# A change to a kernel

A Trainium2 kernel in raw Bass for eight cores. Each change is traced through the code before it is run; then its result is given, and at the end why.

## The inputs

From the reference program:

~~~python
kernel_name = 'mk_seq_preln_d2_jaxref_r8_b1bc8b'
~~~

The reference program's inputs, by name, type and shape, before any split over the cores:

~~~text
L0_attn_x: float32 [8, 256, 128]
L0_attn_Wqkv: float32 [128, 384]
L0_attn_Wproj: float32 [128, 128]
L0_attn_cascade_w: float32 [15]
L0_ffn_w1_w: float32 [512, 128]
L0_ffn_w1_s: float32 [512]
L0_ffn_w2_w: float32 [512, 128]
L0_ffn_w2_s: float32 [512]
L0_ffn_h1_w: float32 [512, 512]
L0_ffn_h1_s: float32 [512]
L0_ffn_h2_w: float32 [512, 512]
L0_ffn_h2_s: float32 [512]
L0_ffn_w3_w: float32 [128, 512]
L0_ffn_w3_s: float32 [128]
L1_attn_W_q: float32 [128, 128]
L1_attn_W_k: float32 [128, 128]
L1_attn_W_v: float32 [128, 128]
L1_attn_W_o: float32 [128, 128]
L1_attn_R: float32 [8, 16]
L1_ffn_gate_w: float32 [128, 8]
L1_ffn_gate_b: float32 [8]
L1_ffn_w1: float32 [8, 128, 512]
L1_ffn_w3: float32 [8, 128, 512]
L1_ffn_w2: float32 [8, 512, 128]
~~~

## The kernel

This version passes the check below. Parts that the changes do not touch are left out, as marked.

~~~python
from contextlib import ExitStack
import numpy as np
import concourse.bass as bass
from concourse import mybir
ALU = mybir.AluOpType
ACT = mybir.ActivationFunctionType
F32 = mybir.dt.float32
BF16 = mybir.dt.bfloat16
I32 = mybir.dt.int32
AX = mybir.AxisListType
P = 128
NCORES, T, D = 8, 256, 128
TB = T // P
BANK = 512
H, HD = 16, 8
HID = 512
HT = HID // P
C, CP = 25, 32
TOP = 32
BITS = 16
ITERS = 10
HG = 4
NG = H // HG
# ... lines 24 to 31 left out
QK_AT = (CP, 2 * CP, 0, 0)
# ... lines 33 to 43 left out
class LayerNorm:
    def __init__(self, nc, r, turn, tp, idle, summed=None):
        self.nc, self.r, self.turn, self.tp, self.idle, self.summed = nc, r, turn, tp, idle, summed
        self.rows = [r.x[:, tb, :] if summed is None else summed[:, tb, 0:D] for tb in range(TB)]
    def vector(self, dve):
        nc, r, turn, sems = self.nc, self.r, self.turn, self.r.norm_sems
        twice, inverse, guess, deviation, root = (r.norm_small[:, i, :] for i in range(5))
        for tb in range(TB):
# ... lines 52 to 56 left out
        for tb in range(TB):
# ... lines 58 to 62 left out
        nc.vector.reciprocal(inverse, twice).then_inc(sems.inverted, 1)
        dve.wait_ge(sems.rooted, turn + 1)
        nc.vector.reciprocal(guess, deviation).then_inc(sems.guessed, 1)
        dve.wait_ge(sems.inverted, turn + 1)
        dve.wait_ge(sems.guessed, turn + 1)
        for tb in range(TB):
            nc.vector.tensor_scalar(root[:, tb:tb + 1], deviation[:, tb:tb + 1], inverse[:, tb:tb + 1], guess[:, tb:tb + 1],
                                    ALU.mult, ALU.add).then_inc(sems.refined, 1)
        for tb in range(TB):
# ... lines 72 to 80 left out
        for tb in range(TB):
            pe.wait_ge(sems.normed, TB * turn + tb + 1)
            nc.tensor.transpose(self.tp[:, tb, 0:P], r.xn[:, tb, :], r.ident[:]).then_inc(sems.turned, 1)
    def scalar(self, act):
# ... lines 85 to 88 left out
        nc.scalar.activation(r.norm_small[:, 3, :], r.norm_moments[:, :, 1], ACT.Sqrt, bias=r.eps[:, 0:1], scale=4.0).then_inc(sems.rooted, 1)
        nc.scalar.activation(r.norm_early[:, 1, :], r.eps[:], (ACT.Exp, ACT.Silu, ACT.Exp, ACT.Silu)[turn])
        if self.summed is not None:
            for tb in range(TB):
                act.wait_ge(sems.normed, TB * turn + tb + 1)
                nc.scalar.activation(r.x[:, tb, :], self.rows[tb], ACT.Copy)
        act.wait_ge(sems.turned, TB * turn + 1)
        nc.scalar.activation(r.xnT[:, 0:P], self.tp[:, 0, 0:P], ACT.Copy)
# ... lines 97 to 126 left out
def project_rotated(nc, r):
    with ExitStack() as ctx:
        def sem(name):
            return ctx.enter_context(nc.semaphore(f"p0_{name}"))
# ... lines 131 to 138 left out
        def _(pe):
# ... lines 140 to 144 left out
            for tb in range(TB):
                last = nc.tensor.matmul(pv[:, tb * D:(tb + 1) * D], r.xnT[:, tb * P:(tb + 1) * P], r.wqkv0[:, 2 * D:3 * D],
# ... lines 147 to 166 left out
        def _(act):
            act.wait_ge(values_ready, 1)
            nc.scalar.activation(r.v0[:].rearrange("p t d -> p (t d)"), pv[:, 0:TB * D], ACT.Copy)
def cascade_attention(nc, r, a):
    with ExitStack() as ctx:
        def sb(name, shape, dt=F32):
            return ctx.enter_context(nc.sbuf_tensor(f"ca_{name}", shape, dt))
        def sem(name):
            return ctx.enter_context(nc.semaphore(f"ca_{name}"))
# ... lines 176 to 187 left out
        attn = sb("attn", [P, TB, D])
        attnT = sb("attnT", [P, TB, P])
        ps = ctx.enter_context(nc.psum_tensor("ca_ps", [P, 2, BANK], F32))
        pb = ctx.enter_context(nc.psum_tensor("ca_pb", [P, BANK], F32))
        pt = ctx.enter_context(nc.psum_tensor("ca_pt", [P, 2, BANK], F32))
        po = ctx.enter_context(nc.psum_tensor("ca_po", [P, TB, H, HD], F32))
        pf = ctx.enter_context(nc.psum_tensor("ca_pf", [P, TB, BANK], F32))
        (scored, scores_copied, bias_ready, maxed, exped, inverted, mixed, turned, probT_copied, weighed,
         all_inverted, normed, attn_turned, attnT_copied) = (sem(n) for n in (
             "scored scores_copied bias_ready maxed exped inverted mixed turned probT_copied weighed "
             "all_inverted normed attn_turned attnT_copied").split())
        block = ctx.enter_context(nc.Block())
        norm = LayerNorm(nc, r, 1, pt, pb[:], pf)
        @block.sync
        def _(sp):
            load_rest(sp, r, a)
        @block.gpsimd
        def _(pool):
            mask_queries(nc, pool, r, EARLY, H)
# ... lines 207 to 213 stand in the diff
            pool.wait_ge(r.stacks_cleared, 3)
            nc.gpsimd.memset(r.v32[:, :, :, HD:HD + 1], 1.0)
            pool.wait_ge(r.ff_w_loaded, 16 * 10)
            nc.gpsimd.tensor_tensor(r.w3T[:], r.w3T[:], r.s3[:].unsqueeze(1).broadcast_to((P, HT, D)), ALU.mult)
        @block.tensor
        def _(pe):
            def score(h):
                pe.wait_ge(r.masked, h + 1)
                if h >= 2:
                    pe.wait_ge(scores_copied, h - 1)
                for tb in range(TB):
                    mine = slice(AT[tb].stop - P, AT[tb].stop)
                    nc.tensor.matmul(ps[:, h % 2, AT[tb]], r.queries[:, h, tb * P:(tb + 1) * P], r.kT[:, 0:KEYS[tb]],
                                     start=True, stop=False, skip_group_check=True)
                    last = nc.tensor.matmul(ps[:, h % 2, mine], r.ident_b[:], r.causal[:], start=False, stop=True,
                                            skip_group_check=True)
                last.then_inc(scored, 1)
            def bias(h):
                for n, tb in enumerate(ORDER):
                    pe.wait_ge(mixed, TB * (h - 1) + n + 1)
                    last = nc.tensor.matmul(pb[:, 0:KEYS[tb]], mix[:, (h - 1) % 2, tb:tb + 1].broadcast_to((P, P)),
                                            prob[:, (h - 1) % 2, AT[tb]], start=(n == 0), stop=(n == TB - 1),
                                            skip_group_check=True)
# ... lines 237 to 244 left out
            def weigh(h):
                pe.wait_ge(probT_copied, h + 1)
                own = slice(h * HD, (h + 1) * HD)
                nc.tensor.matmul(po[:, 0, h, :], probT[:, h % 2, 0:P], r.v0[:, 0, own], start=True, stop=True,
                                 skip_group_check=True)
                nc.tensor.matmul(po[:, 1, h, :], probT[:, h % 2, P:2 * P], r.v0[:, 0, own], start=True, stop=False,
                                 skip_group_check=True)
                nc.tensor.matmul(po[:, 1, h, :], probT[:, h % 2, 2 * P:3 * P], r.v0[:, 1, own], start=False, stop=True,
                                 skip_group_check=True).then_inc(weighed, 1)
# ... lines 254 to 270 left out
            for tb in range(TB):
                nc.tensor.matmul(pf[:, tb, 0:D], r.ident[:], r.x[:, tb, :], start=True, stop=False)
# ... lines 273 to 275 left out
            for tb in range(TB):
                pe.wait_ge(attnT_copied, tb + 1)
                nc.tensor.matmul(pf[:, tb, 0:D], attnT[:, tb, :], r.wo0[:], start=False, stop=True).then_inc(r.x_made, 1)
            norm.tensor(pe)
        @block.scalar
        def _(act):
            def copy_scores(h):
# ... lines 283 to 285 left out
                nc.scalar.activation(scores[:, h % 2, :], ps[:, h % 2, 0:P + T], ACT.Copy, scale=-1.0).then_inc(scores_copied, 1)
            def exps(h):
                for n, tb in enumerate(ORDER):
# ... lines 289 to 291 left out
                    nc.scalar.activation(prob[:, h % 2, AT[tb]], biased[:, h % 2, AT[tb]], ACT.Exp, scale=-1.0,
# ... lines 293 to 299 left out
            nc.scalar.activation(attnT[:, 0, :], pt[:, 0, 0:P], ACT.Copy).then_inc(attnT_copied, 1)
            norm.scalar(act)
        @block.vector
        def _(dve):
            def peak(h):
# ... lines 305 to 307 left out
                for tb in ORDER:
                    if h:
                        nc.vector.tensor_tensor_reduce(biased[:, h % 2, AT[tb]], scores[:, h % 2, AT[tb]], pb[:, 0:KEYS[tb]],
                                                       op0=ALU.add, op1=ALU.min, scale=1.0, scalar=2 * BIG,
# ... lines 312 to 315 left out
            def mixing(h):
                for n, tb in enumerate(ORDER):
                    dve.wait_ge(exped, TB * h + n + 1)
                    nc.vector.reciprocal(rden[:, h % 2, tb:tb + 1], den[:, tb, h:h + 1]).then_inc(inverted, 1)
                    dve.wait_ge(inverted, TB * h + n + 1)
# ... lines 321 to 335 left out
            nc.vector.reciprocal(rall[:], den[:]).then_inc(all_inverted, 1)
# ... lines 337 to 345 left out
def feed_forward(nc, r):
    with ExitStack() as ctx:
        def sb(name, shape, dt=F32):
            return ctx.enter_context(nc.sbuf_tensor(f"ff_{name}", shape, dt))
        def sem(name):
            return ctx.enter_context(nc.semaphore(f"ff_{name}"))
# ... lines 352 to 360 left out
        def _(pe):
            pe.wait_ge(r.ff_w_loaded, 16 * 10)
            for f in range(HT):
                own = slice(f * P, (f + 1) * P)
                nc.tensor.matmul(pu[:, f, 0:T], r.w1T[:, own], r.xnT[:], start=True, stop=True)
                nc.tensor.matmul(pu[:, f, T:2 * T], r.w2T[:, own], r.xnT[:], start=False, stop=True,
                                 skip_group_check=True).then_inc(up, 1)
# ... lines 368 to 381 left out
            for k in range(HT):
                pe.wait_ge(gelued, HT + k + 1)
                for tb in range(TB):
                    last = nc.tensor.matmul(po[:, tb, 0:D], hid[:, 2, k, tb * P:(tb + 1) * P], r.w3T[:, k, :],
# ... lines 386 to 390 left out
        def _(act):
            act.wait_ge(r.ff_w_loaded, 16 * 10)
            for f in range(HT):
# ... lines 394 to 396 left out
                nc.scalar.activation(gate[:, f % 2, :], pu[:, f, 0:T], ACT.Silu, scale=r.s1[:, f:f + 1]).then_inc(gated, 1)
            for layer in range(2):
                for f in range(HT):
                    act.wait_ge(summed, layer * HT + f + 1)
                    nc.scalar.activation(hid[:, layer + 1, f, :], ph[:, f % 2, 0:T], ACT.Gelu,
                                         scale=(r.sh1, r.sh2)[layer][:, f:f + 1]).then_inc(gelued, 1)
            norm.scalar(act)
        @block.vector
        def _(dve):
# ... lines 406 to 410 left out
            for tb in range(TB):
                dve.wait_ge(out_ready, tb + 1)
                nc.vector.tensor_tensor(r.x[:, tb, :], r.x[:, tb, :], po[:, tb, 0:D], ALU.add).then_inc(r.x_made, 1)
            norm.vector(dve)
def project_hashed(nc, r):
    with ExitStack() as ctx:
        def sem(name):
            return ctx.enter_context(nc.semaphore(f"p1_{name}"))
# ... lines 419 to 424 left out
        def _(pe):
            pe.wait_ge(r.attn1_w_loaded, 16 * 4)
            for s in range(2):
                nc.tensor.matmul(pp[:, s, 0:T], r.wqkv1[:, s * D:(s + 1) * D], r.xnT[:], start=True, stop=True).then_inc(projected, 1)
            pe.wait_ge(r.hash_loaded, 16 * H)
            pe.wait_ge(q_ready, 1)
            for tb in range(TB):
                nc.tensor.matmul(ph[:, tb, 0:H * BITS], r.q1T[:, tb * P:(tb + 1) * P], r.hash_rows[:], start=True,
# ... lines 433 to 435 left out
        def _(act):
            act.wait_ge(projected, 1)
            nc.scalar.activation(r.q1T[:], pp[:, 0, 0:T], ACT.Copy).then_inc(q_ready, 1)
        @block.vector
        def _(dve):
            dve.wait_ge(projected, 2)
            nc.vector.tensor_copy(r.k1T[:], pp[:, 1, 0:T])
            for tb in range(TB):
                dve.wait_ge(hashed, tb + 1)
                nc.vector.tensor_scalar(r.bits[:, tb, :, 0, :], ph[:, tb, 0:H * BITS].rearrange("p (h i) -> p h i", i=BITS),
                                        0.0, None, ALU.is_le).then_inc(signed, 1)
            for tb in range(TB):
                dve.wait_ge(signed, tb + 1)
                nc.vector.tensor_scalar(r.bits[:, tb, :, 1, :], r.bits[:, tb, :, 0, :], -1.0, 1.0, ALU.mult, ALU.add)
def clustered_attention(nc, r):
    with ExitStack() as ctx:
        def sb(name, shape, dt=F32):
            return ctx.enter_context(nc.sbuf_tensor(f"cl_{name}", shape, dt))
        def sem(name):
            return ctx.enter_context(nc.semaphore(f"cl_{name}"))
        def per_group(name):
            return [sem(f"{name}{g}") for g in range(NG)]
        rounds = ITERS + 1
        LAG = 2
# ... lines 460 to 466 stand in the diff
        parts = sb("parts", [P, 2, 3, T], BF16)
        W = HG * CP
        ROUNDS = TOP // 8
        GP = HG * TB
        GIVEN = HG * (HD + 1)
        cent_own = sb("cent_own", [P, H * CP])
        cl_size = sb("cl_size", [P, NG])
        cl_rsize = sb("cl_rsize", [P, NG])
        scale = sb("scale", [P, NG])
        top_logit = sb("top_logit", [P, NG, 2])
        total = sb("total", [P, NG, 2])
        ex = sb("ex", [P, NG, T])
        work = sb("work", [P, NG, T])
        best = sb("best", [P, NG, TOP])
        mass = sb("mass", [P, NG])
        base = sb("base", [P, NG, T])
        baseT = sb("baseT", [P, NG, T])
        labelT_f = sb("labelT_f", [P, NG, T])
        given = sb("given", [P, NG, HG, HD + 1])
        peak = sb("peak", [P, NG, GP])
        probT = sb("probT", [P, HG, TB, T])
        outT = sb("outT", [P, 2, T])
        rden = sb("rden", [P, TB, HG])
        factor = sb("factor", [P, TB, HG])
        picked = sb("picked", [P, TB, HG, HD])
        attn = sb("attn", [P, TB, D])
        attnT = sb("attnT", [P, TB, P])
        ps = ctx.enter_context(nc.psum_tensor("cl_ps", [P, 2, BANK], F32))
        pst = ctx.enter_context(nc.psum_tensor("cl_pst", [P, 2, BANK], F32))
        pm = ctx.enter_context(nc.psum_tensor("cl_pm", [P, NG, T], BF16))
        pw = ctx.enter_context(nc.psum_tensor("cl_pw", [P, TB, T], F32))
# ... lines 498 to 504 stand in the diff
        tokens_at = slice(3 * P, 3 * P + NG)
# ... lines 506 to 514 stand in the diff
         bars, far_bars, rows_moved) = (sem(n) for n in (
             "tallied summed cl_sized size_inverted scale_ready cent_ready labels_turned labelT_copied logits_ready peaked "
             "logit_maxed softmaxed total_inverted base_ready base_turned base_copied valued masked gave kept own_labels "
             "bars far_bars rows_moved").split())
        (scored, maxed, peak_split, parts_ready, turned, rows_ready, scoredT, exped, weighed, outT_copied, out_turned,
         den_inverted, factored, picked_ready, out_ready, featuresT, features_copied) = (sem(n) for n in (
             "scored maxed peak_split parts_ready turned rows_ready scoredT exped weighed outT_copied out_turned "
             "den_inverted factored picked_ready out_ready featuresT features_copied").split())
        taken, topped, massed, mass_given = (per_group(n) for n in ("taken", "topped", "massed", "mass_given"))
        final = len(steps) - NG
        block = ctx.enter_context(nc.Block())
        norm = LayerNorm(nc, r, 3, ps, po_bank[:], pst)
        @block.tensor
        def _(pe):
            def clear_counts():
                for b in range(2):
                    nc.tensor.matmul(ps[:, b, 0:2 * P], r.warm[:, 0:P], r.warm[:, 0:2 * P], start=True, stop=True)
            def count(n, g):
                if n >= NG:
# ... lines 534 to 540 stand in the diff
                        nc.tensor.matmul(ps[j * CP:(j + 1) * CP, n % 2, at],
# ... lines 542 to 557 stand in the diff
                pe.wait_ge(scaled, n + 1)
                if n >= len(steps) - 2:
                    pe.wait_ge(labelled, n - 1)
                for tb in range(TB):
                    last = nc.tensor.transpose(pst[:, n % 2, tb * P:(tb + 1) * P], far_rows[:, n % 2, tb * P:(tb + 1) * P], r.ident[:])
                last.then_inc(by_token, 1)
            def turn_bits():
                for tb in range(TB):
                    for g in range(NG):
                        last = nc.tensor.transpose(bits_at[tb][:, g, :],
                                                   r.bits[:, tb, g * HG:(g + 1) * HG, :, :].rearrange("p j e i -> p (j e i)"),
                                                   r.ident_b[:])
                    last.then_inc(bits_turned, 1)
            def project_by_tokens(i):
                third = (0, 2)[i]
                if i:
                    pe.wait_ge(q1_ready, 1)
                for tb in range(TB):
                    last = nc.tensor.matmul(po_bank[:, i * TB * D + tb * D:i * TB * D + (tb + 1) * D], r.xnT[:, tb * P:(tb + 1) * P],
                                            r.wqkv1[:, third * D:(third + 1) * D], start=True, stop=True)
                last.then_inc(by_tokens, 1)
            def sum_queries(g):
                for i in range(3):
                    for tb in range(TB):
                        last = nc.tensor.matmul(pn[:, g * W:(g + 1) * W], r.qtok[:, i, tb, :], group_labels(g, tb),
                                                start=(i == tb == 0), stop=(i == 2 and tb == TB - 1))
                last.then_inc(summed, 1)
            def tally(g):
                for tb in range(TB):
                    last = nc.tensor.matmul(ps[:, 0, tokens_at][:, g:g + 1], group_labels(g, tb), r.ones_b[:, 0:1],
                                            start=(tb == 0), stop=(tb == TB - 1), skip_group_check=True)
                last.then_inc(tallied, 1)
            def turn_labels(g):
                for tb in range(TB):
                    last = nc.tensor.transpose(pm[:, g, tb * P:(tb + 1) * P], group_labels(g, tb), r.ident_b[:])
                last.then_inc(labels_turned, 1)
# ... lines 594 to 600 stand in the diff
            def turn_base(g):
                pe.wait_ge(base_ready, g + 1)
                if g:
                    pe.wait_ge(kept, g)
                for t in range(TB):
                    last = nc.tensor.transpose(pbase[:, t * P:(t + 1) * P], base[:, g, t * P:(t + 1) * P], r.ident[:])
                last.then_inc(base_turned, 1)
            def value(g):
                pe.wait_ge(base_copied, g + 1)
                for t in range(TB):
                    last = nc.tensor.matmul(pbase[:, rest_at].rearrange("p (j d) -> p j d", d=HD), baseT[:, g, t * P:(t + 1) * P],
                                            r.v32[:, t, g * HG:(g + 1) * HG, 0:HD], start=(t == 0), stop=(t == TB - 1))
                last.then_inc(valued, 1)
            def give(g):
                pe.wait_ge(masked, g + 1)
                pe.wait_ge(mass_given[g], 1)
# ... lines 617 to 620 left out
            def score(h):
# ... lines 622 to 628 left out
                for tb in range(TB):
                    last = nc.tensor.matmul(ps[:, h % 2, tb * T:(tb + 1) * T], r.qs[:, h, tb * P:(tb + 1) * P], r.ks[:, h, :],
                                            start=True, stop=True)
                last.then_inc(scored, 1)
            def turn_parts(g):
# ... lines 634 to 636 left out
                for tb in range(TB):
                    last = nc.tensor.transpose(pm[:, 0, tb * P:(tb + 1) * P], group_labels(g, tb), r.ident_b[:])
# ... lines 639 to 650 left out
            def weigh(g, heads):
# ... lines 652 to 654 left out
                for kb in range(TB):
                    for j in heads:
                        last = nc.tensor.matmul(pw[j * CP:(j + 1) * CP, 0, :], r.v32[:, kb, g * HG + j, :], probT[:, j, kb, :],
                                                start=(kb == 0), stop=(kb == TB - 1), skip_group_check=True)
                last.then_inc(weighed, len(heads))
            def turn_out(g):
                pe.wait_ge(outT_copied, g + 1)
                if g:
                    pe.wait_ge(picked_ready, g)
                for tb in range(TB):
                    last = nc.tensor.transpose(po[:, tb, :, :].rearrange("p j c -> p (j c)"), outT[:, g % 2, tb * P:(tb + 1) * P],
                                               r.ident[:])
                last.then_inc(out_turned, 1)
            pe.wait_ge(r.masks_loaded, 16 * 4)
            clear_counts()
            for n, g in steps:
# ... lines 671 to 681 stand in the diff
                    project_by_tokens(1)
                if n == 8:
                    pe.wait_ge(v_ready, 1)
                if n >= 8:
# ... lines 686 to 692 stand in the diff
            pe.wait_ge(labelled, final + 1)
            sum_queries(0)
            tally(0)
            turn_distance(len(steps) - 2)
            logits(0)
            turn_distance(len(steps) - 1)
            turn_labels(0)
            pe.wait_ge(cl_sized, 1)
            for g in range(1, NG):
                pe.wait_ge(labelled, final + g + 1)
                sum_queries(g)
            for g in range(1, NG):
                tally(g)
            pe.wait_ge(labelT_copied, 1)
            for g in range(1, NG):
                turn_labels(g)
# ... lines 709 to 733 left out
            pe.wait_ge(softmaxed, NG)
# ... lines 735 to 770 left out
            scoreT(15)
            value(3)
            weigh(3, (0, 1))
            weigh(3, (2, 3))
            give(3)
            for tb in range(TB):
                nc.tensor.matmul(pst[:, tb, 0:D], r.ident[:], r.x[:, tb, :], start=True, stop=False)
            turn_out(NG - 1)
            keep_warm(nc, r, pw[:].rearrange("p b t -> p (b t)"), 5)
            for tb in range(TB):
                pe.wait_ge(out_ready, NG)
                nc.tensor.transpose(ps[:, tb, 0:P], attn[:, tb, :], r.ident[:]).then_inc(featuresT, 1)
            for tb in range(TB):
                pe.wait_ge(features_copied, TB)
                nc.tensor.matmul(pst[:, tb, 0:D], attnT[:, tb, :], r.wo1[:], start=False, stop=True).then_inc(r.x_made, 1)
            norm.tensor(pe)
        @block.scalar
# ... lines 788 to 798 stand in the diff
                act.wait_ge(logit_maxed, g + 1)
                nc.scalar.activation(ex[:, g, :], pl[g], ACT.Exp, bias=top_logit[:, g, 1:2], scale=scale[:, g:g + 1],
                                     accum_out=total[:, g, 0:1]).then_inc(softmaxed, 1)
            def finish(g):
                act.wait_ge(total_inverted, g + 1)
                act.wait_ge(topped[g], 1)
                nc.scalar.activation(base[:, g, :], work[:, g, :], ACT.Relu, scale=total[:, g, 1:2]).then_inc(base_ready, 1)
            def copy_labels(first, last):
                act.wait_ge(labels_turned, last)
                nc.scalar.activation(labelT_f[:, first:last, :], pm[:, first:last, :], ACT.Copy).then_inc(labelT_copied, 1)
            def copy_base(g):
                act.wait_ge(base_turned, g + 1)
                nc.scalar.activation(baseT[:, g, :], pbase[:, 0:T], ACT.Copy).then_inc(base_copied, 1)
            def keep(g):
                act.wait_ge(gave, g + 1)
                dst = r.base_out[:, :, g * HG:(g + 1) * HG, :].rearrange("p t j d -> p t (j d)")
                nc.scalar.activation(dst, pbase[:, given_at].rearrange("p (t n) -> p t n", t=TB), ACT.Copy).then_inc(kept, 1)
            def copy_rows(h):
                g, j = h // HG, h % HG
                act.wait_ge(turned, g + 1)
                own = slice(j * CP, (j + 1) * CP)
                nc.scalar.activation(r.qs[own, h, :], pm[own, 0, :], ACT.Copy).then_inc(rows_ready, 1)
            def raise_bars(g, heads):
                act.wait_ge(topped[g], 1)
                for j in heads:
                    own = slice(j * CP, j * CP + C)
                    nc.scalar.activation(r.ks[own, g * HG + j, :], work[own, g, :], ACT.Copy, scale=-BIG, bias=-BIG).then_inc(bars, 1)
            def exps(h):
# ... lines 827 to 829 left out
                nc.scalar.activation(probT[:, h % HG, :, :].rearrange("p b t -> p (b t)"), pst[:, h % 2, :], ACT.Exp, scale=SCALE).then_inc(exped, 1)
            def copy_out(g):
# ... lines 832 to 834 left out
                nc.scalar.activation(outT[:, g % 2, :], pw[:, 0, :], ACT.Copy).then_inc(outT_copied, 1)
            for n, g in steps:
                fill(n)
                if n < TB:
                    act.wait_ge(bits_turned, n + 1)
                    nc.scalar.activation(r.bitsT[:, :, n * P:(n + 1) * P], bits_at[n], ACT.Copy, scale=-1.0,
                                         bias=1.0).then_inc(bits_copied, 1)
                if n == LAG:
                    act.wait_ge(by_tokens, 1)
                    nc.scalar.activation(r.q1[:], po_bank[:, 0:TB * D], ACT.Copy).then_inc(q1_ready, 1)
                if n == LAG + 2:
                    act.wait_ge(by_tokens, 2)
                    nc.scalar.activation(r.v32[:, :, :, 0:HD],
                                         po_bank[:, TB * D:2 * TB * D].rearrange("p (t h d) -> p t h d", t=TB, h=H),
                                         ACT.Copy).then_inc(v_ready, 1)
                if n >= 1:
                    scale_distance(n - 1)
            scale_distance(len(steps) - 1)
            softmax(0)
            copy_labels(0, 1)
            copy_labels(1, NG)
# ... lines 856 to 907 left out
            nc.scalar.activation(attnT[:, 0, :], ps[:, 0, 0:P], ACT.Copy).then_inc(features_copied, 1)
            norm.scalar(act)
        @block.gpsimd
        def _(pool):
            def split_part(s, i):
                src = (r.q1T, r.k1T, r.q1)[s][:]
                to = [parts[:, s, m, :] if s < 2 else r.qtok[:, m, :, :].rearrange("p t d -> p (t d)") for m in range(3)]
                if i:
                    pool.wait_ge(split_steps, 4 * s + i)
# ... lines 917 to 923 left out
                op.then_inc(split_steps, 1)
# ... lines 925 to 927 left out
            def place_labels(g):
                pool.wait_ge(labelT_copied, 1 if g == 0 else 2)
                for j in range(HG):
                    own = slice(j * CP, (j + 1) * CP)
# ... lines 932 to 936 left out
            def raise_far_bars(g):
                pool.wait_ge(topped[g], 1)
                pool.wait_ge(own_labels, min(NG, g + 1) * HG)
                for j in (2, 3):
                    own = slice(j * CP, j * CP + C)
# ... lines 942 to 952 left out
        def _(sp):
            for s in range(2):
                sp.wait_ge(split_steps, 4 * (s + 1))
                sp.dma_start(r.parts_dram[s].rearrange("a p t -> p a t"), parts[:, s, :, :]).then_inc(stored, 16)
            sp.wait_ge(stored, 16 * 2)
            sp.wait_ge(r.stacks_cleared, 2)
            for s, (dst, slots) in enumerate(((r.qs, Q_SLOTS), (r.ks, K_SLOTS))):
                for i, part in enumerate(slots):
                    for j in range(HG):
                        at = QK_AT[j] + i * HD
                        sp.dma_start(dst[at:at + HD, j::HG, :], r.parts_dram[s, part].rearrange(
                            "(g j d) t -> j d g t", j=HG, d=HD)[j]).then_inc(r.stacks_loaded, 16)
        @block.vector
        def _(dve):
            def move(n, g):
                dve.wait_ge(filled_ready, n + 1)
                nc.vector.copy_predicated(spread[:, g, :, 0:C],
# ... lines 970 to 977 stand in the diff
                dve.wait_ge(by_token, n + 1)
                nc.vector.tensor_reduce(least[:, g, :].rearrange("p (t j) -> p t j", t=TB), by_cluster(n), AX.X,
                                        ALU.min).then_inc(leasts, 1)
            def label(n, g):
                dve.wait_ge(leasts, n + 1)
                nc.vector.tensor_tensor(r.label[:, :, g * HG:(g + 1) * HG, 0:C], by_cluster(n),
                                        least[:, g, :].rearrange("p (t j) -> p t j", t=TB).unsqueeze(3).broadcast_to((P, TB, HG, C)),
                                        ALU.is_equal).then_inc(labelled, 1)
            def centroids(g):
                dve.wait_ge(summed, 1 if g == 0 else NG)
                own = slice(g * W, (g + 1) * W)
                nc.vector.tensor_tensor(cent_own[:, own], pn[:, own], r.head_mask[:, own], ALU.mult).then_inc(cent_ready, 1)
            def count_tokens(first, last):
                dve.wait_ge(tallied, last)
                nc.vector.tensor_scalar(cl_size[:, first:last], ps[:, 0, tokens_at][:, first:last], 1.0, None,
                                        ALU.max).then_inc(cl_sized, 1)
            def invert_sizes(first, last):
                dve.wait_ge(cl_sized, 1 if first == 0 else 2)
                nc.vector.reciprocal(cl_rsize[:, first:last], cl_size[:, first:last]).then_inc(size_inverted, 1)
            def scales(first, last):
                dve.wait_ge(size_inverted, 1 if first == 0 else 2)
                nc.vector.tensor_scalar(scale[:, first:last], cl_rsize[:, first:last], SCALE, None, ALU.mult).then_inc(scale_ready, 1)
# ... lines 1000 to 1002 left out
            def scale_top(g):
                dve.wait_ge(peaked, g + 1)
                dve.wait_ge(scale_ready, 1 if g == 0 else 2)
                nc.vector.tensor_tensor(top_logit[:, g, 1:2], top_logit[:, g, 0:1], scale[:, g:g + 1],
                                        ALU.mult).then_inc(logit_maxed, 1)
            def invert_total(g):
                dve.wait_ge(softmaxed, g + 1)
                nc.vector.reciprocal(total[:, g, 1:2], total[:, g, 0:1]).then_inc(total_inverted, 1)
# ... lines 1011 to 1025 left out
            def give_mass(g):
                dve.wait_ge(massed[g], 1)
                dve.wait_ge(total_inverted, g + 1)
                nc.vector.tensor_scalar(given[:, g, :, HD], r.pair_mask[:, :, HD], mass[:, g:g + 1], total[:, g, 1:2],
# ... lines 1030 to 1034 left out
            def peaks(h):
                g, j = h // HG, h % HG
                dve.wait_ge(scored, h + 1)
                nc.vector.tensor_reduce(peak[:, g, j * TB:(j + 1) * TB], ps[:, h % 2, :].rearrange("p (b t) -> p b t", b=TB), AX.X, ALU.max,
                                        negate=True).then_inc(maxed, 1)
            def first_part(g):
                dve.wait_ge(maxed, (g + 1) * HG)
                nc.vector.tensor_copy(r.label[:, :, g * HG:(g + 1) * HG, C].rearrange("p t j -> p j t"),
                                      peak[:, g, :].rearrange("p (j t) -> p j t", t=TB)).then_inc(peak_split, 1)
            def second_part(g):
                first, second = (r.label[:, :, g * HG:(g + 1) * HG, C + m].rearrange("p t j -> p j t") for m in range(PARTS))
# ... lines 1046 to 1048 left out
            def move_rows(h):
                g, j = h // HG, h % HG
                dve.wait_ge(turned, g + 1)
                own = slice(j * CP, (j + 1) * CP)
                nc.vector.tensor_copy(r.qs[own, h, :], pm[own, 0, :]).then_inc(rows_moved, 1)
            def invert_den(g):
                dve.wait_ge(out_turned, g + 1)
                nc.vector.reciprocal(rden[:], po[:, :, :, HD]).then_inc(den_inverted, 1)
            def factors(g):
                dve.wait_ge(kept, g + 1)
                dve.wait_ge(den_inverted, g + 1)
                nc.vector.tensor_tensor(factor[:], rden[:], r.base_out[:, :, g * HG:(g + 1) * HG, HD], ALU.mult).then_inc(factored, 1)
            def exact_part(g):
                dve.wait_ge(factored, g + 1)
                nc.vector.tensor_tensor(picked[:], po[:, :, :, 0:HD], factor[:].unsqueeze(3).broadcast_to((P, TB, HG, HD)),
                                        ALU.mult).then_inc(picked_ready, 1)
            def add_rest(g):
                dve.wait_ge(picked_ready, g + 1)
                nc.vector.tensor_tensor(attn[:, :, g * HG * HD:(g + 1) * HG * HD].rearrange("p t (j d) -> p t j d", d=HD),
                                        picked[:], r.base_out[:, :, g * HG:(g + 1) * HG, 0:HD], ALU.add).then_inc(out_ready, 1)
            def combine(g):
                invert_den(g)
                factors(g)
# ... lines 1072 to 1082 stand in the diff
            centroids(0)
            count_tokens(0, 1)
            invert_sizes(0, 1)
            nearest(*before_last)
            scales(0, 1)
            top(0)
            scale_top(0)
            label(*before_last)
            nearest(*last)
            label(*last)
            take(0, 0)
            invert_total(0)
            take(0, 1)
            count_tokens(1, NG)
            take(0, 2)
            centroids(1)
            invert_sizes(1, NG)
            take(0, 3)
            scales(1, NG)
# ... lines 1102 to 1189 left out
            nc.vector.tensor_copy(attnT[:, 1, :], ps[:, 1, 0:P]).then_inc(features_copied, 1)
            norm.vector(dve)
def mixture(nc, r, out_dram):
    with ExitStack() as ctx:
        def sb(name, shape, dt=F32):
            return ctx.enter_context(nc.sbuf_tensor(f"me_{name}", shape, dt))
        def sem(name):
            return ctx.enter_context(nc.semaphore(f"me_{name}"))
# ... lines 1198 to 1217 left out
        top, total, rtotal, pair, rpair = (small[:, i, :] for i in range(5))
        units = [(e, f) for e in range(E) for f in range(HT)]
        @block.tensor
        def _(pe):
            def up_project(u):
# ... lines 1223 to 1226 left out
                nc.tensor.matmul(pu[:, u % DEEP, T:2 * T], r.e_w3[:, e, f * P:(f + 1) * P], r.xnT[:], start=False,
                                 stop=True, skip_group_check=True).then_inc(up, 1)
            def down(u):
# ... lines 1230 to 1233 left out
                for tb in range(TB):
                    last = nc.tensor.matmul(po[:, e % 2, tb * D:(tb + 1) * D], hid[:, u % DEEP, tb * P:(tb + 1) * P],
                                            r.e_w2[:, e * HT + f, :], start=(f == tb == 0), stop=(f == HT - 1),
                                            skip_group_check=True)
# ... lines 1238 to 1260 left out
        def _(dve):
# ... lines 1262 to 1268 left out
            def add_expert(e):
# ... lines 1270 to 1272 left out
                for tb in range(TB):
                    nc.vector.scalar_tensor_tensor(r.x[:, tb, :], po[:, e % 2, tb * D:(tb + 1) * D], comb[:, tb, e:e + 1],
# ... lines 1275 to 1285 left out
            def softmax_logits():
                dve.wait_ge(exped, 1)
                nc.vector.tensor_reduce(total, prob[:, :, 0:E], AX.X, ALU.add).then_inc(step, 1)
                dve.wait_ge(step, 6)
                nc.vector.reciprocal(rtotal, total).then_inc(step, 1)
# ... lines 1291 to 1301 left out
            def weights():
# ... lines 1303 to 1306 left out
                nc.vector.reciprocal(rpair, pair).then_inc(step, 1)
# ... lines 1308 to 1344 left out
def load_rest(sp, r, a):
# ... lines 1346 to 1350 left out
    sp.dma_start(r.s3[:], a["L0_ffn_w3_s"].unsqueeze(0).broadcast_to((P, D))).then_inc(r.ff_w_loaded, 16)
    for i, name in enumerate(("L1_attn_W_q", "L1_attn_W_k", "L1_attn_W_v")):
        sp.dma_start(r.wqkv1[:, i * D:(i + 1) * D], a[name]).then_inc(r.attn1_w_loaded, 16)
    sp.dma_start(r.wo1[:], a["L1_attn_W_o"]).then_inc(r.attn1_w_loaded, 16)
    sp.wait_ge(r.consts_ready, 2)
    for h in range(H):
        sp.dma_start(r.hash_rows[h * HD:(h + 1) * HD, h * BITS:(h + 1) * BITS], a["L1_attn_R"]).then_inc(r.hash_loaded, 16)
    for dst, name in ((r.label, "first_labels"), (r.ties, "tie_rows"),
# ... lines 1359 to 1365 left out
def turn_rotary_weights(nc, pool, r):
    pool.wait_ge(r.wqkv0_loaded, 16)
    for odd in range(2):
        for s in range(2):
            src = r.wqkv0[:, s * D:(s + 1) * D].rearrange("p (h i e) -> p h i e", i=HD // 2, e=2)[:, :, :, odd]
            dst = r.wrot[:, odd, s, :].rearrange("p (h a i) -> p h a i", a=2, i=HD // 2)
            nc.gpsimd.tensor_copy(dst, src.unsqueeze(2).broadcast_to((P, H, 2, HD // 2))).then_inc(r.rotary_weights, 1)
def program(nc, a, out):
    with ExitStack() as ctx:
        def sb(name, shape, dt=F32):
            return ctx.enter_context(nc.sbuf_tensor(name, shape, dt))
        r = Resident()
        r.x, r.xn, r.xnT = sb("x", [P, TB, D]), sb("xn", [P, TB, D]), sb("xnT", [P, T])
        r.ident, r.ident_b, r.causal = sb("ident", [P, P]), sb("ident_b", [P, P], BF16), sb("causal", [P, P], BF16)
        r.eps, r.warm = sb("eps", [P, TB]), sb("warm", [P, BANK], BF16)
        r.norm_stats, r.norm_moments = sb("norm_stats", [P, TB, 6]), sb("norm_moments", [P, TB, 2])
        r.norm_small, r.norm_early = sb("norm_small", [P, 5, TB]), sb("norm_early", [P, 2, TB])
        r.wqkv0, r.wo0, r.rot = sb("wqkv0", [P, 3 * D]), sb("wo0", [P, D]), sb("rot", [P, 2, 2, T])
        r.wrot, r.cascade = sb("wrot", [P, 2, 2, D]), sb("cascade", [P, H - 1])
        r.cascade_t = sb("cascade_t", [P, H - 1])
        r.head_rows = sb("head_rows", [P, H])
        r.qT, r.kT, r.v0 = sb("qT", [P, T]), sb("kT", [P, T]), sb("v0", [P, TB, D])
        r.queries = sb("queries", [P, H, T])
        r.w1T, r.w2T = sb("w1T", [P, HID]), sb("w2T", [P, HID])
        r.h1T, r.h2T = sb("h1T", [P, HT, HID]), sb("h2T", [P, HT, HID])
        r.w3T, r.s3 = sb("w3T", [P, HT, D]), sb("s3", [P, D])
        r.s1, r.s2, r.sh1, r.sh2 = (sb(n, [P, HT]) for n in ("s1", "s2", "sh1", "sh2"))
        r.wqkv1, r.wo1 = sb("wqkv1", [P, 3 * D]), sb("wo1", [P, D])
        r.q1T, r.k1T, r.q1 = sb("q1T", [P, T]), sb("k1T", [P, T]), sb("q1", [P, TB * D])
        r.qtok = sb("qtok", [P, 3, TB, D], BF16)
        r.v32 = sb("v32", [P, TB, H, CP])
# ... lines 1397 to 1403 stand in the diff
        r.qs, r.ks = sb("qs", [P, H, T], BF16), sb("ks", [P, H, T], BF16)
        r.parts_dram = nc.dram_tensor("qk_parts", [2, 3, P, T], BF16, kind="Internal").ap()
        r.e_w1, r.e_w3 = sb("e_w1", [P, E, HID]), sb("e_w3", [P, E, HID])
        r.e_w2 = sb("e_w2", [P, E * HT, D])
        r.gate_w, r.gate_b = sb("gate_w", [P, E]), sb("gate_b", [P, E])
        def sem(name):
            return ctx.enter_context(nc.semaphore(name))
        r.x_loaded, r.ident_loaded, r.masks_loaded = sem("x_loaded"), sem("ident_loaded"), sem("masks_loaded")
        r.wqkv0_loaded, r.rot_loaded, r.cascade_loaded = sem("wqkv0_loaded"), sem("rot_loaded"), sem("cascade_loaded")
        r.attn_w_loaded, r.ff_w_loaded, r.attn1_w_loaded = sem("attn_w_loaded"), sem("ff_w_loaded"), sem("attn1_w_loaded")
        r.hash_loaded, r.moe_w_loaded = sem("hash_loaded"), sem("moe_w_loaded")
        r.out_stored, r.warm_ready = sem("out_stored"), sem("warm_ready")
        r.x_made, r.norm_sems = sem("x_made"), NormSemaphores()
        (r.norm_sems.stats_ready, r.norm_sems.aggregated, r.norm_sems.var_ready, r.norm_sems.rooted, r.norm_sems.inverted, r.norm_sems.guessed, r.norm_sems.refined,
         r.norm_sems.normed, r.norm_sems.turned) = (
             sem(f"norm_{n}") for n in "stats_ready aggregated var_ready rooted inverted guessed refined normed turned".split())
# ... lines 1420 to 1429 left out
def shape_constants():
# ... lines 1431 to 1446 left out
    init = (np.arange(C) * (T - 1) / (C - 1)).astype(np.int64)
    pick = np.zeros((P, TB, H, CP), bf)
# ... lines 1449 to 1451 left out
    k["tie_rows"] = (np.arange(P) % CP * 2.0 ** -19).astype(f).reshape(P, 1)
    own = np.arange(P)[:, None] // CP == np.arange(HG)[None, :]
    k["head_rows"] = (np.arange(P)[:, None] // HD == np.arange(H)[None, :]).astype(f)
    k["head_mask"] = np.repeat(k["head_rows"], CP, axis=1)
    k["pair_mask"] = own[:, :, None].astype(f) * np.ones((1, 1, HD + 1), f)
    return k
def kernel(**inputs):
# ... lines 1459 to 1471 left out
    out = nc.dram_tensor("out", (T, D), F32, kind="ExternalOutput").ap()
# ... lines 1473 to 1477 left out
~~~

## The check

Each version is built for the chip and then run in the instruction-level simulator with its race detector on. The run must end, and the outputs must be finite and agree with the reference within bounds. A version can fail by a data race, a semaphore race, a deadlock, NaN or inf, wrong values, a read of memory that it has not written, or a refusal by the build. The simulator fills memory that was never written with NaN and refuses most reads of bytes that still belong to an earlier tile.

## Change 1, to the kernel above

~~~diff
--- before.py
+++ after.py
@@ -207,7 +207,6 @@
             nc.gpsimd.memset(r.spread[:, :, :, 0:C], 0.0)
             nc.gpsimd.memset(r.spread[:, :, :, C:CP], 1.0)
             nc.gpsimd.memset(r.ones_b[:], 1.0)
-            nc.gpsimd.memset(r.share_b[:], 1.0 / BITS)
             nc.gpsimd.memset(r.qs[:], 0.0).then_inc(r.stacks_cleared, 1)
             nc.gpsimd.memset(r.ks[:], 1.0).then_inc(r.stacks_cleared, 1)
             nc.gpsimd.memset(r.v32[:], 0.0).then_inc(r.stacks_cleared, 1)
@@ -460,7 +459,7 @@
         steps = [(n, n % NG) for n in range(rounds * NG)]
         spread = r.spread
         filled = sb("filled", [P, 2, C])
-        rsize = sb("rsize", [P, 2])
+        rsize, fresh = sb("rsize", [P, NG]), sb("fresh", [P, 2])
         far_rows = sb("far_rows", [P, 2, T])
         least = sb("least", [P, NG, TB * HG])
         left = sb("left", [P, 3, T])
@@ -498,7 +497,8 @@
         po_bank = ctx.enter_context(nc.psum_tensor("cl_po", [P, BANK], F32))
         po = po_bank[:, 0:TB * HG * CP].rearrange("p (t j c) -> p t j c", t=TB, c=CP)
         pbase = ctx.enter_context(nc.psum_tensor("cl_pbase", [P, BANK], F32))
-        bits_at = (pm[:, :, 0:P], pw[:].rearrange("p b t -> p (b t)").bitcast(BF16).rearrange("p (g t) -> p g t", g=NG)[:, :, 0:P])
+        filled_at = pm[:].rearrange("p g t -> p (g t)").bitcast(F32)[:, 0:C]
+        bits_at = (po_bank[:, TB * D:2 * TB * D].bitcast(BF16).rearrange("p (g t) -> p g t", g=NG), pw[:].rearrange("p b t -> p (b t)").bitcast(BF16).rearrange("p (g t) -> p g t", g=NG)[:, :, 0:P])
         pn = po_bank[:]
         pl = (ps[:, 1, 0:T], pst[:, 0, 0:T], pst[:, 1, 0:T], pw[:, 1, :])
         pd = (pbase[:, 0:T], pw[:, 0, :])
@@ -506,9 +506,9 @@
         def group_labels(g, tb):
             return r.label[:, tb, g * HG:(g + 1) * HG, :].rearrange("p h c -> p (h c)")
         rest_at, given_at = (slice(T, T + HG * HD), slice(T + HG * HD, T + HG * HD + TB * GIVEN))
-        (labelled, counted, filled_ready, moved, totalled, inverted, far, scaled, by_token, leasts, split_steps, stored, bits_turned,
+        (labelled, counted, filled_ready, moved, inverted, sized, far, scaled, by_token, leasts, split_steps, stored, bits_turned,
          bits_copied, by_tokens, q1_ready, v_ready) = (sem(n) for n in (
-             "labelled counted filled_ready moved totalled inverted far scaled by_token leasts split_steps stored bits_turned "
+             "labelled counted filled_ready moved inverted sized far scaled by_token leasts split_steps stored bits_turned "
              "bits_copied by_tokens q1_ready v_ready").split())
         (tallied, summed, cl_sized, size_inverted, scale_ready, cent_ready, labels_turned, labelT_copied, logits_ready, peaked,
          logit_maxed, softmaxed, total_inverted, base_ready, base_turned, base_copied, valued, masked, gave, kept, own_labels,
@@ -534,7 +534,9 @@
                     pe.wait_ge(labelled, n - NG + 1)
                 elif n >= 2:
                     pe.wait_ge(moved, n - 1)
-                    pe.wait_ge(inverted, n - 1)
+                    pe.wait_ge(sized, n)
+                if n >= 1:
+                    pe.wait_ge(filled_ready, n)
                 for tb in range(TB):
                     for j in range(HG):
                         at = slice(j * CP, j * CP + C)
@@ -542,16 +544,14 @@
                                          r.bits[:, tb, g * HG + j, :, :].rearrange("p e i -> p (e i)"), r.label[:, tb, g * HG + j, 0:C],
                                          start=(tb == 0), stop=(tb == TB - 1), skip_group_check=True)
                     for j in range(HG):
-                        last = nc.tensor.matmul(ps[j * CP:(j + 1) * CP, n % 2, P:P + C], r.ones_b[:], r.label[:, tb, g * HG + j, 0:C],
-                                                start=False, stop=(tb == TB - 1), skip_group_check=True)
+                        nc.tensor.matmul(filled_at[j * CP:(j + 1) * CP, :], r.ones_b[:], r.label[:, tb, g * HG + j, 0:C],
+                                         start=(tb == 0), stop=(tb == TB - 1), skip_group_check=True)
+                    for j in range(HG):
+                        last = nc.tensor.matmul(ps[j * CP:(j + 1) * CP, n % 2, 2 * P:2 * P + 1], r.label[:, tb, g * HG + j, :],
+                                                r.ones_b[:, 0:1], start=False, stop=(tb == TB - 1), skip_group_check=True)
                 last.then_inc(counted, 1)
-            def total(n, g):
+            def distance(n, g):
                 pe.wait_ge(moved, n + 1)
-                for j in range(HG):
-                    last = nc.tensor.matmul(ps[j * CP:(j + 1) * CP, n % 2, 2 * P:2 * P + 1], spread[:, g, j, :], r.share_b[:],
-                                            start=True, stop=True, skip_group_check=True)
-                last.then_inc(totalled, 1)
-            def distance(n, g):
                 nc.tensor.matmul(pd[n % 2], spread[:, g, :, :].rearrange("p j c -> p (j c)"), r.bitsT[:, g, :],
                                  start=True, stop=True).then_inc(far, 1)
             def turn_distance(n):
@@ -594,7 +594,7 @@
             def logits(g):
                 pe.wait_ge(cent_ready, g + 1)
                 if g == 0:
-                    pe.wait_ge(inverted, len(steps))
+                    pe.wait_ge(sized, len(steps) + 1)
                 if g in (1, 2):
                     pe.wait_ge(labelled, len(steps) - 2 + g)
                 nc.tensor.matmul(pl[g], cent_own[:, g * W:(g + 1) * W], r.k1T[:], start=True, stop=True).then_inc(logits_ready, 1)
@@ -671,11 +671,9 @@
                 count(n, g)
                 if n == 0:
                     turn_bits()
-                if n >= 1:
-                    total(*steps[n - 1])
                 if n == 1:
+                    pe.wait_ge(bits_copied, TB)
                     project_by_tokens(0)
-                    pe.wait_ge(bits_copied, TB)
                 if n >= 1:
                     distance(*steps[n - 1])
                 if n == 3:
@@ -686,7 +684,6 @@
                     nc.tensor.matmul(po_bank[:, 0:T], r.warm[:, 0:P], r.warm[:, 0:T], start=True, stop=True)
                 if n >= 2:
                     turn_distance(n - 2)
-            total(*steps[-1])
             distance(*steps[-1])
             pe.wait_ge(v_ready, 1)
             pe.wait_ge(split_steps, 3 * 4)
@@ -788,11 +785,11 @@
         def _(act):
             def fill(n):
                 act.wait_ge(counted, n + 1)
-                nc.scalar.activation(filled[:, n % 2, :], ps[:, n % 2, P:P + C], ACT.Copy).then_inc(filled_ready, 1)
+                nc.scalar.activation(filled[:, n % 2, :], filled_at, ACT.Copy).then_inc(filled_ready, 1)
             def scale_distance(n):
-                act.wait_ge(inverted, n + 1)
+                act.wait_ge(sized, n + 2)
                 act.wait_ge(far, n + 1)
-                nc.scalar.activation(far_rows[:, n % 2, :], pd[n % 2], ACT.Identity, scale=rsize[:, n % 2:n % 2 + 1],
+                nc.scalar.activation(far_rows[:, n % 2, :], pd[n % 2], ACT.Identity, scale=rsize[:, n % NG:n % NG + 1],
                                      bias=r.ties[:, 0:1]).then_inc(scaled, 1)
             def softmax(g):
                 act.wait_ge(scale_ready, 1 if g == 0 else 2)
@@ -970,8 +967,12 @@
                                           filled[:, n % 2, :].bitcast(I32).unsqueeze(1).broadcast_to((P, HG, C)),
                                           ps[:, n % 2, 0:P].rearrange("p (j c) -> p j c", c=CP)[:, :, 0:C]).then_inc(moved, 1)
             def invert(n):
-                dve.wait_ge(totalled, n + 1)
-                nc.vector.reciprocal(rsize[:, n % 2:n % 2 + 1], ps[:, n % 2, 2 * P:2 * P + 1]).then_inc(inverted, 1)
+                dve.wait_ge(counted, n + 1)
+                nc.vector.reciprocal(fresh[:, n % 2:n % 2 + 1], ps[:, n % 2, 2 * P:2 * P + 1]).then_inc(inverted, 1)
+            def keep_size(n, g):
+                dve.wait_ge(inverted, n + 1)
+                nc.vector.copy_predicated(rsize[:, g:g + 1], ps[:, n % 2, 2 * P:2 * P + 1].bitcast(I32),
+                                          fresh[:, n % 2:n % 2 + 1]).then_inc(sized, 1)
             def by_cluster(n):
                 return pst[:, n % 2, 0:T].rearrange("p (t j c) -> p t j c", t=TB, c=CP)[:, :, :, 0:C]
             def nearest(n, g):
@@ -1072,11 +1073,15 @@
                 exact_part(g)
                 add_rest(g)
             dve.wait_ge(r.masks_loaded, 16 * 4)
+            nc.vector.memset(rsize[:], 1.0).then_inc(sized, 1)
+            invert(0)
             for n, g in steps:
                 move(n, g)
                 if n >= LAG:
                     nearest(*steps[n - LAG])
-                invert(n)
+                keep_size(n, g)
+                if n + 1 < len(steps):
+                    invert(n + 1)
                 if n >= LAG:
                     label(*steps[n - LAG])
             before_last, last = steps[-LAG:]
@@ -1397,7 +1402,7 @@
         r.hash_rows = sb("hash_rows", [P, H * BITS])
         r.bits, r.bitsT = sb("bits", [P, TB, H, 2, BITS], BF16), sb("bitsT", [P, NG, T], BF16)
         r.label = sb("label", [P, TB, H, CP], BF16)
-        r.ties, r.ones_b, r.share_b = sb("ties", [P, 1]), sb("ones_b", [P, CP], BF16), sb("share_b", [P, 1], BF16)
+        r.ties, r.ones_b = sb("ties", [P, 1]), sb("ones_b", [P, CP], BF16)
         r.spread = sb("spread", [P, NG, HG, CP], BF16)
         r.head_mask, r.pair_mask = sb("head_mask", [P, H * CP]), sb("pair_mask", [P, HG, HD + 1])
         r.base_out = sb("base_out", [P, TB, H, HD + 1])
~~~

### Trace

1. Hunks in order.
- gpsimd drops the `share_b` memset.
- `rsize` becomes [P, NG] and `fresh` [P, 2] is added.
- `filled_at` is an fp32 view of `pm` columns 0:25. `bits_at[0]` moves from `pm` to `po_bank` columns 256:512.
- `totalled` goes, `sized` comes.
- `count` gains waits on `sized` and `filled_ready`, sends filled counts to the `pm` bank, and puts cluster sizes in `ps` column 256.
- `total` is removed and its `moved` wait goes to `distance`. `logits(0)` waits for `sized`.
- At n == 1 the `bits_copied` wait moves ahead of `project_by_tokens(0)`.
- `fill` and `scale_distance` read the new places.
- DVE gains `keep_size`, a memset of `rsize`, and `invert` one step ahead.
- `r.share_b` is gone.

2. Removed block. `share_b` was read only by `total`, which is also gone. Its memset carried no increment, so `stacks_cleared` still counts the same.

3. Sizes. Is the new column the same number as before? Previously `spread` rows were summed with weight 1/16. Each token sets 16 of the 32 (e, i) rows, so the sum was the cluster size. Now `label[:, tb, head, :]` (M = 32) times `ones_b[:, 0:1]` (N = 1) gives the size on row j*32+c. An empty cluster used to retain its old `spread`. `keep_size` retains its old `rsize`, and `rsize` is now per group (n % 4), so step n+4 meets its own group. The initial picks give each cluster a token. The values agree.

4. Written-bits in `ps`. At tb = 0 the four bit-count matmuls with `start=True` each clear quadrant j of bank n%2. The size matmuls with `start=False` come after all four. Column 256 is clear, so tb = 0 overwrites and tb = 1 adds. The Trainium skill's PSUM page gives this rule per bank and quadrant. In `pm`, each `filled_at` quadrant starts its own group at tb = 0. It adds at tb = 1, with nothing else in that bank clearing it between. Both groups accumulate properly.

5. Does `filled_at`, now a single buffer, get overwritten early? `count(n)` waits `filled_ready >= n`, which is `fill(n-1)`. For n = 1 that is value 1, for n = 20 value 20, for n = 43 value 43. ACT reads after `counted >= n+1`, incremented by the last matmul of the count. At the tail, `turn_labels(0)` rewrites `pm`. It follows `turn_distance(43)`, which waits `scaled >= 44`, and ACT issues `scale_distance(43)` after `fill(43)` on a strict FIFO. Covered.

6. `ps` reuse. `keep_size(n)` leaves `sized` = n+2, because the memset gave 1. For n = 2 the wait is `sized >= 2`, which is `keep_size(0)`. For n = 3 it is 3, `keep_size(1)`. For n >= 4 `labelled >= n-3` is waited. `label(n-4)` is issued in DVE trip n-2 after `move(n-2)` and `keep_size(n-2)`, so the bank is free. `invert(n-1)` reads the other bank. At the tail `tally(0)` writes bank 0 after `labelled >= 41`: `label(40)` is in trip 42, behind `keep_size(42)`. `invert(43)` reads bank 1. `logits(0)` writes bank 1 after `sized >= 45`, and the total is 1 + 44 = 45.

7. Can the early `invert(n+1)` deadlock? In trip n DVE needs `counted >= n+2`, so `count(n+1)` must run. For n+1 >= 4 it needs `labelled >= n-2`, from `label(n-3)` in trip n-1, which is done. For n+1 = 2 or 3 it needs `moved >= n` and `sized >= n+1`, from trip n-1. It also needs `fill(n)`, behind `scale_distance(n-2)`, which needs `sized >= n` and `far >= n-1`. PE's earlier `distance(n-1)` needs `moved >= n`, from trip n-1. Nothing needs trip n's label. In the last trip `n + 1 < len(steps)` skips the call. No cycle.

8. `bits_at[0]` in `po_bank`: 256 fp32 columns view as 512 bf16, four groups of 128. ACT copies it in trips 0 and 1. `project_by_tokens(0)` would write that bank, and now waits `bits_copied >= 2` first. ACT trip 1 needs `counted >= 2`, and `count(1)` precedes the wait on PE. `project_by_tokens(1)` overwrites columns 256:512 after `q1_ready`. No collision.

9. `rsize` and `fresh`. `keep_size(n)` waits `inverted >= n+1` for its `fresh` column. `invert(n+1)` overwrites the column last read by `keep_size(n-1)`, but waits `counted >= n+2`, and `count(n+1)` had waited `labelled >= n-2` (for n+1 = 2 or 3 `sized >= n+1`), which follows `keep_size(n-1)`. ACT's `scale_distance(n)` waits `sized >= n+2`. `keep_size(n+4)` rewrites the column after `nearest(n+2)` waited `by_token >= n+3`, which follows `scaled >= n+3`. The increments of `sized` all come from DVE, in one order.

10. Legality. `copy_predicated(rsize, mask, fresh)` follows `move`'s operand order: out, int32 mask, data. The mask is PSUM, the data SBUF, so one PSUM tensor input. All operands start at partition 0. A zero size is bit pattern 0 and any positive one is nonzero.

11. Does `reciprocal` meet zero? Label columns 25 to 31 start in `pick`, made with zeros, though the filling lines are left out. With zeros there, rows 25 to 31 of each quadrant get size 0 and `fresh` becomes inf, as an empty cluster also would. The mask is zero on just those rows, so `rsize` keeps 1.0 or its older value. ACT reads only `rsize`, never `fresh`, so no inf multiplies `pd`. The outputs stay finite. Whether an intermediate inf in a discarded cell is itself refused is not settled by the printed code, and the Trainium skill does not say.

12. Weighing. Order, bank use, bits and values all close. The riskiest new access is the size column read by `invert`, closed for ordering by `counted >= n+1` and for value by the predicated copy in `keep_size`. The remaining doubt is the contained inf in `fresh`. The forecast is a pass, with failure by inf on the way as the main alternative.

Verdict before the run: it passes the check (chance of passing: 62 in 100).

### Result

The version produced NaN or inf.

~~~text
NonfiniteError: cl_fresh has 28 nonfinite elements, 21.875%
~~~

## Trying a fix

Step 11 found this fault. The message's 28 nonfinite elements in `cl_fresh` are rows 25 to 31 of four quadrants, 21.875% of the 128 rows. The predicate acts too late. A size floor of 1 before `reciprocal` cures these rows and empty clusters.

~~~diff
--- before.py
+++ after.py
@@ -460,5 +460,5 @@
         spread = r.spread
         filled = sb("filled", [P, 2, C])
-        rsize, fresh = sb("rsize", [P, NG]), sb("fresh", [P, 2])
+        rsize, fresh, floored = sb("rsize", [P, NG]), sb("fresh", [P, 2]), sb("floored", [P, 2])
         far_rows = sb("far_rows", [P, 2, T])
         least = sb("least", [P, NG, TB * HG])
@@ -969,7 +969,10 @@
             def invert(n):
                 dve.wait_ge(counted, n + 1)
-                nc.vector.reciprocal(fresh[:, n % 2:n % 2 + 1], ps[:, n % 2, 2 * P:2 * P + 1]).then_inc(inverted, 1)
+                nc.vector.tensor_scalar(floored[:, n % 2:n % 2 + 1], ps[:, n % 2, 2 * P:2 * P + 1], 1.0, None,
+                                        ALU.max).then_inc(inverted, 1)
+                dve.wait_ge(inverted, 2 * n + 1)
+                nc.vector.reciprocal(fresh[:, n % 2:n % 2 + 1], floored[:, n % 2:n % 2 + 1]).then_inc(inverted, 1)
             def keep_size(n, g):
-                dve.wait_ge(inverted, n + 1)
+                dve.wait_ge(inverted, 2 * n + 2)
                 nc.vector.copy_predicated(rsize[:, g:g + 1], ps[:, n % 2, 2 * P:2 * P + 1].bitcast(I32),
                                           fresh[:, n % 2:n % 2 + 1]).then_inc(sized, 1)
~~~

Every `reciprocal` input is now at least 1, and real sizes stay unchanged. The mask still reads the raw size, so empty clusters keep their old `rsize`. `inverted` gains two per step, and both waits follow that count. The new tile takes 8 bytes per partition. The main risk is a later fault hidden so far, such as a race over `rsize` between its memset and the predicated copies, or over the moved PSUM regions. A pass is the likelier outcome. Chance of passing: 80 in 100.

The patched version passed the check.

The run confirms that flooring the size before the division clears the message; the patched version was not run on a chip. It did not test the empty-cluster case on its own. The forecast's "Every `reciprocal` input is now at least 1" is secured by the patch only for the call in `invert`; the kernel's other `reciprocal` calls are untouched. The patch cures the fault and gives up none of the change, but adds one DVE instruction and one wait per step. By the code `rsize` receives the same values in both versions, so what the floor removes is the inf in `fresh` alone.

## Why change 1 failed

The check lists "NaN or inf" apart from its demand on the outputs, so it covers intermediates. Before the change, `spread[:, :, :, C:CP]` held 1.0, and with `share_b` = 1/16 over 128 partitions the padding rows summed to 8. By the code, `copy_predicated` discards the inf and ACT reads only `rsize`, so only the checker objects; the failing version was not run on a chip.

The trace in hindsight. Step 11 reached the place, but called refusal of a discarded inf unsettled, although the check's list of failures names "NaN or inf" without limiting it to the outputs. Step 12 weighed that certain event as a remaining doubt and forecast a pass.

Step 3 prepared the error. "The values agree" was tested only for clusters, not for the padding rows, where the old sum was 8 and the new one is 0. Step 2 is true in what it says of `share_b`, but it did not note that the removed `total` kept the divisor nonzero on those rows. Padding scale also changes from 1/8 to 1.0, which is harmless because `by_cluster` takes only `0:C`; the patched version keeps that 1.0, since its mask still reads the raw size.

Step 8 is wrong that ACT copies `bits_at[0]` in trips 0 and 1: it copies `bits_at[0]` in trip 0 and `bits_at[1]`, which lies in `pw`, in trip 1. The wait for `bits_copied >= 2` covers both, so its conclusion stands. The counts in steps 5 to 9 hold for the failing version on a recount against the printed waits. In the patched version `inverted` gains two per step, so the wait that step 9 gives as `inverted >= n+1` is now for `2 * n + 2`.

To carry over. When a divisor is computed from a different operand, evaluate it on padding rows as well as real ones; under a check that refuses inf on the way, a predicated copy after the reciprocal comes too late.
